# A change to a kernel

A Trainium2 kernel in raw Bass. Each change is traced through the code before it is run; then its result is given, and at the end why.

## The inputs

From the reference program:

~~~python
kernel_name = 'mk_hybrid_d1_jaxref_r4_891d67'
~~~

The reference program's inputs, by name, type and shape:

~~~text
L0_attn_a_x: float32 [8, 512, 256]
L0_attn_a_w_qkv: float32 [256, 3072]
L0_attn_a_w_out: float32 [1024, 256]
L0_attn_a_b_out: float32 [256]
L0_attn_b_w_aq: float32 [256, 8, 128]
L0_attn_b_w_ak: float32 [256, 8, 128]
L0_attn_b_w_av: float32 [256, 8, 128]
L0_attn_b_w_ao: float32 [8, 128, 256]
L0_ffn_norm_w: float32 [256]
L0_ffn_gate_w: float32 [8, 256]
L0_ffn_gate_b: float32 [8]
L0_ffn_mlp1_w: float32 [8, 512, 256]
L0_ffn_mlp1_b: float32 [8, 512]
L0_ffn_mlp2_w: float32 [8, 256, 256]
L0_ffn_mlp2_b: float32 [8, 256]
~~~

## The kernel

This version passes the check below. Parts that the changes do not touch are left out, as marked.

~~~python
from contextlib import ExitStack
from math import log2
import numpy as np
import concourse.bass as bass
from concourse import mybir
F32 = mybir.dt.float32
F32R = mybir.dt.float32r
I32 = mybir.dt.int32
U32 = mybir.dt.uint32
ALU = mybir.AluOpType
ACT = mybir.ActivationFunctionType
AX = mybir.AxisListType.X
NB, N, D = 8, 512, 256
TT = N // 128
NT = NB * TT
E, HID = 8, 256
NS = 2 * NT + E - 1
NSP = 72
WIDE = 1280
OFF = [0, 128, 384, 768]
PTO = [0, 512, 1024, 896]
LIMIT, ALPHA = 7.0, 1.702
C_ID, C_IOTA, C_TRI, C_P, C_TOK, C_I8 = 0, 128, 256, 384, 385, 417
C_N = 432
class Sem:
    def __init__(self, h, step):
        self.h, self.step, self.n = h, step, 0
    def tick(self):
        self.n += self.step
        return (self, self.n)
class Queue:
    def __init__(self):
        self.items, self.waited = [], {}
    def wait(self, *tokens):
        for t in tokens:
            if t is None:
                continue
            if isinstance(t, list):
                self.wait(*t)
                continue
            s, v = t
            if self.waited.get(id(s), 0) < v:
                self.waited[id(s)] = v
                self.items.append(lambda e, s=s, v=v: e.wait_ge(s.h, v))
    def go(self, fn, *tokens, sig=None):
        self.wait(*tokens)
        if sig is None:
            self.items.append(fn)
            return None
        t = sig.tick()
        self.items.append(lambda e: fn(e).then_inc(sig.h, sig.step))
        return t
    def play(self, e):
        for f in self.items:
            f(e)
def program(nc, T):
    ctx = ExitStack()
    PE, AC, DV, PO, SP = Queue(), Queue(), Queue(), Queue(), Queue()
    sems = {}
    def S(name, step=1):
        if name not in sems:
            sems[name] = Sem(ctx.enter_context(nc.semaphore(name)), step)
        return sems[name]
    def dma(dst, src, name, *tokens):
        return SP.go(lambda e: e.dma_start(dst, src), *tokens, sig=S(name, 16))
    def dram(name, shape):
        return nc.dram_tensor(name, shape, F32).ap()
    with ctx:
        def sb(name, shape, dt=F32, c=ctx):
            return c.enter_context(nc.sbuf_tensor(name, shape, dt))
        bank = [ctx.enter_context(nc.psum_tensor(f"bank{i}", [128, 512], F32)) for i in range(8)]
# ... lines 72 to 77 left out
        bout = sb("bout", [128, D])
# ... lines 79 to 81 left out
        mhalf = sb("mhalf", [128, TT])
        stage = sb("stage", [128, 2, 512])
# ... lines 84 to 91 left out
        WO = sb("WO", [128, 8, D])
# ... lines 93 to 100 left out
        etab = sb("etab", [1, NSP], I32)
        t_cst = [dma(cst[:], T["c_cst"], "d_cst"), dma(bout[:], T["b_out"].partition_broadcast(128), "d_cst")]
        t_cst = t_cst[-1]
        t_mh = DV.go(lambda e: e.memset(mhalf[:], -0.5), sig=S("v_mh"))
        for q in (PE, AC, DV, PO):
            q.wait(t_cst)
        PO.wait(t_mh)
        def bias_rows():
            braw = stage[:, 0, 0:48]
            t = dma(braw, T["mlp_b"], "d_b0")
            t_bh = AC.go(lambda e: e.copy(bh[:], braw), t, sig=S("a_bh"))
            t_bl = DV.go(lambda e: e.tensor_tensor(bl[:], braw, bh[:].bitcast(F32), ALU.subtract), t_bh, t, sig=S("v_bl"))
            dma(bD[0].rearrange("(p n) -> p n", p=128), bh[:].bitcast(F32), "d_b1", t_bh)
            dma(bD[1].rearrange("(p n) -> p n", p=128), bl[:].bitcast(F32), "d_b1", t_bl)
        wsplit, t_raw, wo_free, t_gw = {}, {}, {}, []
        def load_raw(ph, last_proj):
            return [[dma(raw1[:, 4 * i:4 * i + 4], T["w1"][:, 4 * i:4 * i + 4], f"d_raw{ph}{i}", last_proj)
                     for i in range(2)], dma(raw2, T["w2"].rearrange("p x k n -> p (x k n)"), f"d_raw{ph}2", last_proj)]
        def split_weights(ph, slots, free, extra):
            parts = [(c, kc) for c in (0, 2, 4, 1, 3, 5) for kc in range(2)]
            loaded, ns = [], len(slots)
            def load(n):
                c, kc = parts[n]
                loaded.append(dma(slots[n % ns], T["qkv"][ph][:, kc, c * 512:(c + 1) * 512], f"d_st{ph}_{n % ns}",
                                  free[n % ns], extra))
            for n in range(ns):
                load(n)
            yield
            for n, (c, kc) in enumerate(parts):
                k = n % ns
                cs = slice(c * 512, (c + 1) * 512)
                t = loaded[n]
                a = AC.go(lambda e, k=k, kc=kc, cs=cs: e.copy(Wh[:, kc, cs], slots[k]), t, extra, sig=S("a_whi"))
                b = DV.go(lambda e, k=k, kc=kc, cs=cs: e.tensor_tensor(
                    Wl[:, kc, cs], slots[k], Wh[:, kc, cs].bitcast(F32), ALU.subtract), a, t, extra, sig=S("v_wlo"))
                free[k] = [a, b]
                if n + ns < len(parts):
                    load(n + ns)
                wsplit[(ph, c)] = [a, b]
                yield
        def attention(ph, start, t_prev):
            A = ph == 0
            HU = 2 if A else 1
            KD = 64 if A else 128
            NU = NB * 8
            c = ExitStack()
            def b(name, shape, dt=F32):
                return sb(f"{name}_{ph}", shape, dt, c)
            with c:
                tab = b("tab", [128, 16, 512]) if A else b("tab", [128, 3, 512])
                NX = 2 if A else 3
                X = b("X", [128, NX, TT, D])
                xn = b("xn", [128, TT, D])
                xTh = b("xTh", [128, 2, 512], F32R)
                xTl = b("xTl", [128, 2, 512], F32R)
                Qh, Ql, Kh, Kl = (b(f"q{i}", [128, 2, 512], F32R) for i in range(4))
                V = b("V", [128, 2, TT, 512])
                NP = 3 if A else 2
                P = b("P", [128, NP, WIDE])
                PT = b("PT", [128, 2, WIDE])
                OT = b("OT", [128, 8, 512])
                mx = b("mx", [128, NP, 4])
                nm = b("nm", [128, NP, 4])
                rs = b("rs", [128, NP, 4])
                rc = b("rc", [128, NP, 4])
                sts = b("st", [128, 2, TT, 6])
                mvs = b("mv", [128, 2, TT, 2])
                ves = b("ve", [128, 2, TT])
                rstds = b("rstd", [128, 2, TT])
                xs = b("xs", [128, TT, D])
                hh = b("hh", [128, TT, D])
                hT = b("hT", [128, 2, 512])
                ss = b("ss", [128, TT])
                r2 = b("r2", [128, TT])
                lg = b("lg", [128, TT, E])
                v8 = b("v8", [128, TT, E])
                i8 = b("i8", [128, TT, E], U32)
                if8 = b("if8", [128, TT, E])
                dv = b("dv", [128, TT])
                if A:
                    xl = xn
                else:
                    xl = b("xl", [128, TT, D])
                    rp = b("rp", [128, 2, 2, 512])
                    rf = b("rf", [128, 2, 512])
                    yg = b("yg", [128, 4, 2, D])
                jobs = []
                k0 = dma(X[:, 0], T["x"][0].rearrange("(t p) d -> p t d", p=128), "d_x0") if A else None
                if A:
                    weights = split_weights(0, [OT[:, i] for i in range(8)], [None] * 8, None)
                    next(weights)
                    t_tab = [dma(tab[:, 4 * i:4 * i + 4], T["tab"][ph][:, 4 * i:4 * i + 4], f"d_tab{i}", start)
                             for i in range(4)]
                    dma(nw[:], T["norm_w"].partition_broadcast(128), "d_gw")
                    dma(gw[:], T["gate_wT"], "d_gw")
                    t_gw.append(dma(gb[:], T["gate_b"].partition_broadcast(128), "d_gw"))
                    wo_free[0] = dma(WO[:], T["wo"][0], "d_wo0")
                else:
                    t_tab = [dma(tab[:], T["tab"][ph], "d_tab", start)]
                t_wo = wo_free[0]
                if start:
                    for q in (PE, AC, DV, PO):
                        q.wait(start)
                t_x, t_xT, xT_used = {}, {}, [None]
                t_q, t_v, qk_used, v_used = {}, {}, {}, {}
                p_ready, p_exp, p_used = {}, {}, {}
                pt_ready, pt_used, ot_used = {}, {}, {}
                bank_free = {i: None for i in range(8)}
                t_y, t_xpre = {}, {}
                B_Q, B_S, B_T, B_O, B_M = (0, 1), (2, 3), (4, 5), 6, 7
                cnt = {"s": 0, "t": 0}
                def tick(n=1):
                    while jobs and n:
                        n -= 1
                        if next(jobs[0], jobs) is jobs:
                            jobs.pop(0)
                def need(what, key):
                    while key not in what:
                        tick()
                def load_x(bt):
                    k = bt % NX
                    free = t_y.get(bt - NX)
                    if A and bt == 0:
                        t_x[bt] = k0
                        return
                    if A:
                        t_x[bt] = dma(X[:, k], T["x"][bt].rearrange("(t p) d -> p t d", p=128), f"d_x{k}", free)
                        return
                    prev = rD[0].rearrange("(b t p) d -> b p t d", p=128, t=TT)
                    tx = dma(X[:, k], prev[bt], f"d_x{k}", free)
                    for t in range(TT):
                        g = bt * TT + t
                        yield
                        a = DV.go(lambda e, k=k, t=t, g=g: e.scalar_tensor_tensor(
                            X[:, k, t], yg[:, t, 0], w1[:, g:g + 1], X[:, k, t], ALU.mult, ALU.add), tx, t_yg[g],
                            sig=S("v_cb"))
                        yg_free[t] = DV.go(lambda e, k=k, t=t, g=g: e.scalar_tensor_tensor(
                            X[:, k, t], yg[:, t, 1], w2[:, g:g + 1], X[:, k, t], ALU.mult, ALU.add), a, sig=S("v_cb"))
                    t_x[bt] = yg_free[TT - 1]
                t_yg, yg_free = {}, [None] * TT
                def gather_y(bt):
                    for t in range(TT):
                        g = bt * TT + t
                        for j in range(2):
                            t_yg[g] = PO.go(lambda e, t=t, j=j, g=g: e.indirect_dma_start(
                                yg[:, t, j, :], None, yD[0], bass.IndirectOffsetOnAxis(ap=dI[:, j, g:g + 1], axis=0)),
                                yg_free[t], t_prev, sig=S(f"d_yg{t}", 16))
                            yield
                def norm(w, src, dst, ready, free):
                    st, mv, ve, rstd = sts[:, w], mvs[:, w], ves[:, w], rstds[:, w]
                    ts = None
                    for t in range(TT):
                        ts = DV.go(lambda e, t=t: e.bn_stats(st[:, t], src(t)), ready, sig=S("v_st"))
                        if t % 2:
                            yield
                    for t in range(TT):
                        ta = DV.go(lambda e, t=t: e.bn_aggr(mv[:, t], st[:, t]), ts, sig=S("v_ag"))
                    tp = PO.go(lambda e: e.tensor_scalar(ve, mv[:, :, 1], 1e-5, None, ALU.add), ta, sig=S("p_ve"))
                    tp = PO.go(lambda e: e.tensor_tensor(rstd, ve, mhalf[:], ALU.pow), tp, sig=S("p_rs"))
                    for _ in range(5 if A else 4):
                        yield
                    for t in range(TT):
                        tn = DV.go(lambda e, t=t: e.tensor_scalar(dst[:, t], src(t), mv[:, t, 0:1], rstd[:, t:t + 1],
                                                                  ALU.subtract, ALU.mult), tp, free, sig=S("v_xn"))
                        if t % 2:
                            yield
                    return tn
                t_xn, xn_used, xl_used = {}, [None], [None]
                def pre(bt):
                    k = bt % NX
                    tn = yield from norm(0, lambda t: X[:, k, t], xn, t_x[bt], xn_used[0])
                    t_xpre[bt] = tn
                    if A:
                        for t in range(TT):
                            t_xpre[bt] = PO.go(lambda e, t=t: e.tensor_tensor(X[:, k, t], X[:, k, t], bout[:], ALU.add),
                                               tn, sig=S("p_xb"))
                    t_xn[bt] = tn
                def transpose4(src, kc, ready):
                    for t in range(TT):
                        tp = PE.go(lambda e, t=t: e.transpose(bank[B_M][:, t * 128:(t + 1) * 128],
                                                             src[:, t, kc * 128:(kc + 1) * 128], ident),
                                   ready, bank_free[B_M], sig=S("m_tr") if t == TT - 1 else None)
                    return tp
                def xpose(bt, kc):
                    need(t_xn, bt)
                    tp = transpose4(xn, kc, t_xn[bt])
                    if kc == 1:
                        xn_used[0] = tp
                    a = AC.go(lambda e: e.copy(xTh[:, kc], bank[B_M][:]), tp, xT_used[0], sig=S("a_xT"))
                    v = DV.go(lambda e: e.tensor_tensor(xTl[:, kc], bank[B_M][:], xTh[:, kc].bitcast(F32),
                                                        ALU.subtract), a, xT_used[0], sig=S("v_xT"))
                    bank_free[B_M] = [v]
                    t_xT[bt] = [a, v]
                def mm3(out, lh, ll, rh, rl, first, last, sig, *tok):
                    PE.go(lambda e: e.matmul(out, lh, rh, start=first, stop=False), *tok)
                    PE.go(lambda e: e.matmul(out, lh, rl, start=False, stop=False))
                    return PE.go(lambda e: e.matmul(out, ll, rh, start=False, stop=last), sig=sig if last else None)
                def proj_v(u, ts4):
                    bt, p = divmod(u, 8)
# ... lines 300 to 302 left out
                    for t in ts4:
                        bk = bank[B_Q[t % 2]]
                        ts = slice(t * 128, (t + 1) * 128)
                        for kc in range(2):
                            tp = mm3(bk[:], xTh[:, kc, ts], xTl[:, kc, ts], Wh[:, kc, c0:c0 + 512],
                                     Wl[:, kc, c0:c0 + 512], kc == 0, kc == 1, S("m_v"), wsplit[(ph, 4 + p // 4)], t_xT[bt],
                                     bank_free[B_Q[t % 2]])
                        if A:
                            a = DV.go(lambda e, t=t, bk=bk: e.tensor_copy(V[:, vk, t], bk[:]), tp, v_used.get(g - 2),
                                      sig=S("v_v"))
                        else:
                            a = AC.go(lambda e, t=t, bk=bk: e.copy(V[:, vk, t], bk[:]), tp, v_used.get(g - 2),
                                      sig=S("a_v"))
                        bank_free[B_Q[t % 2]] = [a]
                        t_v.setdefault(g, []).append(a)
                    xT_used[0] = tp
                def proj_qk(u, j, later=False):
                    bt, p = divmod(u, 8)
                    k = u % 2
                    H, L = ((Qh, Ql), (Kh, Kl))[j]
                    bk = bank[B_Q[j]]
                    c0 = j * 1024 + p * 128
                    for kc in range(2):
                        tp = mm3(bk[:], Wh[:, kc, c0:c0 + 128], Wl[:, kc, c0:c0 + 128], xTh[:, kc], xTl[:, kc],
                                 kc == 0, kc == 1, S("m_qk"), wsplit[(ph, 2 * j + p // 4)], t_xT[bt], bank_free[B_Q[j]])
                    xT_used[0] = tp
                    used = qk_used.get(u - 2)
                    t_q.setdefault(u, [])
                    if A:
                        a = AC.go(lambda e: e.copy(H[:, k], bk[:]), tp, used, sig=S("a_qk"))
                        def low():
                            v = DV.go(lambda e: e.tensor_tensor(L[:, k], bk[:], H[:, k].bitcast(F32), ALU.subtract), a,
                                      used, sig=S("v_qk"))
                            bank_free[B_Q[j]] = [v]
                            t_q[u].extend([a, v])
                        lows.append(low)
                        return
                    rj = rp[:, j]
                    def rope():
                        DV.go(lambda e: e.tensor_tensor(rj[:, 0], bk[:], tab[:, 1], ALU.mult), tp, rope_free[j],
                              sig=S("v_rp"))
                        DV.go(lambda e: e.tensor_tensor(rj[0:64, 1], bk[64:128, :], tab[64:128, 2], ALU.mult),
                              sig=S("v_rp"))
                        v = DV.go(lambda e: e.tensor_tensor(rj[64:128, 1], bk[0:64, :], tab[0:64, 2], ALU.mult),
                                  sig=S("v_rp"))
                        bank_free[B_Q[j]] = [v]
                        g = PO.go(lambda e: e.tensor_tensor(rf[:, j], rj[:, 0], rj[:, 1], ALU.add), v, rf_free[j],
                                  sig=S("p_rf"))
                        rope_free[j] = rope_done[j] = g
                    if j and later:
                        lows.append(rope)
                    else:
                        rope()
                def proj(u, early=lambda: None, later=False):
                    if u % 4 == 0:
                        early()
                        proj_v(u, range(TT))
                    proj_qk(u, 0)
                    tick()
                    if u % 4:
                        early()
                    proj_qk(u, 1, later)
                rope_done = [None, None]
                def rope_split(u):
                    k = u % 2
                    for j, (H, L) in enumerate(((Qh, Ql), (Kh, Kl))):
                        used = qk_used.get(u - 2)
                        a = AC.go(lambda e, H=H, j=j: e.copy(H[:, k], rf[:, j]), rope_done[j], used, sig=S("a_qk"))
                        l = PO.go(lambda e, H=H, L=L, j=j: e.tensor_tensor(
                            L[:, k], rf[:, j], H[:, k].bitcast(F32), ALU.subtract), a, used, sig=S("p_lo"))
                        rf_free[j] = [a, l]
                        t_q[u] += [a, l]
                rope_free, rf_free = [None, None], [None, None]
                def scores(h, between=()):
                    between = list(between)
                    u, hl = divmod(h, HU)
                    k = u % 2
                    r = slice(64 * hl, 64 * hl + 64) if A else slice(0, 128)
                    pb = h % NP
                    tb = tab[:, h % 16] if A else tab[:, 0]
                    for t in reversed(range(TT)):
                        s = B_S[cnt["s"] % 2]
                        cnt["s"] += 1
                        w = (t + 1) * 128
                        ts = slice(t * 128, w)
                        tp = mm3(bank[s][:, 0:w], Qh[r, k, ts], Ql[r, k, ts], Kh[r, k, 0:w], Kl[r, k, 0:w],
                                 True, True, S("m_s"), t_q[u], bank_free[s])
                        v = DV.go(lambda e, s=s, w=w, t=t: e.tensor_tensor_reduce(
                            out=P[:, pb, OFF[t]:OFF[t] + w], in0=bank[s][:, 0:w], in1=tb[:, 512 - w:512], scale=1.0,
                            scalar=-3e38, op0=ALU.add, op1=ALU.max, accum_out=mx[:, pb, t:t + 1]),
                            tp, t_tab[h % 16 // 4 if A else 0], p_used.get(h - NP), sig=S("v_mx"))
                        bank_free[s] = [v]
                        if lows and h > 1 and t == (1 if A else 3):
                            lows.pop(0)()
                        if between:
                            between.pop(0)()
                        tick()
                    qk_used[u] = tp
                    sc = 0.125 if A else 1.0 / 128
                    t_nm[h] = DV.go(lambda e: e.tensor_scalar(nm[:, pb], mx[:, pb], -sc, None, ALU.mult), v, sig=S("v_nm"))
                t_nm, lows = {}, []
                def exps(h):
                    pb = h % NP
                    sc = 0.125 if A else 1.0 / 128
                    for t in range(TT):
                        ps = P[:, pb, OFF[t]:OFF[t] + (t + 1) * 128]
                        a = AC.go(lambda e, ps=ps, t=t: e.activation(ps, ps, ACT.Exp, bias=nm[:, pb, t:t + 1], scale=sc,
                                                                     accum_out=rs[:, pb, t:t + 1]), t_nm[h], sig=S("a_exp"))
                    p_exp[h] = a
                def scale(h):
                    pb = h % NP
                    r = DV.go(lambda e: e.reciprocal(rc[:, pb], rs[:, pb]), p_exp[h], sig=S("v_rc"))
                    for t in range(TT):
                        ps = P[:, pb, OFF[t]:OFF[t] + (t + 1) * 128]
                        v = DV.go(lambda e, ps=ps, t=t: e.tensor_scalar(ps, ps, rc[:, pb, t:t + 1], None, ALU.mult),
                                  r, sig=S("v_sc"))
                    p_ready[h] = v
                def flip(h):
                    pb = h % NP
                    pt = h % 2
                    pt_ready[h] = []
                    def part(cs):
                        s = B_T[cnt["t"] % 2]
                        cnt["t"] += 1
                        at = 0
                        for cc in cs:
                            for t in range(cc, TT):
                                lastone = cc == cs[-1] and t == TT - 1
                                tp = PE.go(lambda e, at=at, s=s, t=t, cc=cc: e.transpose(
                                    bank[s][:, at:at + 128], P[:, pb, OFF[t] + cc * 128:OFF[t] + cc * 128 + 128], ident),
                                    p_ready[h], bank_free[s], sig=S("m_t") if lastone else None)
                                at += 128
                        dst = PT[:, pt, PTO[cs[0]]:PTO[cs[0]] + at]
                        x = AC.go(lambda e: e.copy(dst, bank[s][:, 0:at]), tp, pt_used.get(h - 2), sig=S("a_pt"))
                        bank_free[s] = [x]
                        p_used[h] = tp
                        pt_ready[h].append(x)
                    return [lambda cs=cs: part(cs) for cs in ((0,), (1, 3), (2,))]
                def attend(u):
                    bt, p = divmod(u, 8)
                    g = u // 4
                    vk = g % 2
                    o = bank[B_O]
                    for cc in range(TT):
                        for hl in range(HU):
                            h = u * HU + hl
                            col = (u % 4) * 128 + hl * 64
                            w = 512 - cc * 128
                            out = o[64 * hl:64 * hl + 64, cc * 128:512] if A else o[:, cc * 128:512]
                            lastone = cc == TT - 1 and hl == HU - 1
                            tp = PE.go(lambda e, out=out, cc=cc, col=col, h=h, w=w: e.matmul(
                                out, V[:, vk, cc, col:col + KD], PT[:, h % 2, PTO[cc]:PTO[cc] + w],
                                start=cc == 0, stop=cc == TT - 1), pt_ready[h], t_v[g], bank_free[B_O],
                                sig=S("m_o") if lastone else None)
                    for hl in range(HU):
                        pt_used[u * HU + hl] = tp
                    if u % 4 == 3:
                        v_used[g] = tp
                    a = AC.go(lambda e: e.copy(OT[:, p], o[:]), tp, ot_used.get(bt - 1), sig=S("a_o"))
                    bank_free[B_O] = [a]
                    t_ot[(bt, p)] = a
                t_ot = {}
                t_x1 = {}
                def outproj(bt, half):
                    for t2 in range(2):
                        t = half * 2 + t2
                        for ch in range(8):
                            tp = PE.go(lambda e, t=t, t2=t2, ch=ch: e.matmul(
                                bank[B_M][:, t2 * 256:t2 * 256 + 256], OT[:, ch, t * 128:(t + 1) * 128], WO[:, ch],
                                start=ch == 0, stop=ch == 7), t_ot[(bt, ch)], t_wo, bank_free[B_M],
                                sig=S("m_y") if t2 == 1 and ch == 7 else None)
                    if half == 1:
                        ot_used[bt] = tp
                    add_x(bt, half, tp)
                def add_x(bt, half, tp):
                    k = bt % NX
                    v = DV.go(lambda e: e.tensor_tensor(X[:, k, 2 * half:2 * half + 2], bank[B_M][:].rearrange(
                        "p (t d) -> p t d", t=2), X[:, k, 2 * half:2 * half + 2], ALU.add), tp, t_xpre[bt], sig=S("v_x1"))
                    bank_free[B_M] = [v]
                    if half:
                        t_x1[bt] = v
                hold = {"hh": None, "xs": None, "xl": None, "hT": None, "lg": None}
                t_hh = {}
                def gate_norm(bt):
                    k = bt % NX
                    tn = yield from norm(1, lambda t: X[:, k, t], xl, t_x1[bt], (xn_used if A else xl_used)[0])
                    for t in range(TT):
                        ta = AC.go(lambda e, t=t: e.activation(xs[:, t], xl[:, t], ACT.Square,
                                                               accum_out=ss[:, t:t + 1]), tn, hold["xs"], sig=S("a_ss"))
                    tg = PO.go(lambda e: e.tensor_scalar(ves[:, 1], ss[:], 1.0 / D, float(np.finfo(np.float32).eps),
                                                         ALU.mult, ALU.add), ta, sig=S("p_v2"))
                    tg = PO.go(lambda e: e.tensor_tensor(r2[:], ves[:, 1], mhalf[:], ALU.pow), tg, sig=S("p_r2"))
                    for _ in range(6 if A else 3):
                        yield
                    yield
                    for t in range(TT):
                        th = DV.go(lambda e, t=t: e.scalar_tensor_tensor(hh[:, t], xl[:, t], r2[:, t:t + 1], nw[:],
                                                                         ALU.mult, ALU.mult), tg, hold["hh"], t_gw, sig=S("v_h"))
                        if t % 2:
                            yield
                    tx = PO.go(lambda e: e.tensor_tensor(xs[:], X[:, k], xl[:], ALU.add), ta, tn, sig=S("p_xs"))
                    (xn_used if A else xl_used)[0] = [th, tx]
                    t_y[bt] = [tx]
                    dh = dma(hD[ph].rearrange("(b t p) d -> b p t d", p=128, t=TT)[bt], hh[:], "d_h", th)
                    dx = dma(rD[ph].rearrange("(b t p) d -> b p t d", p=128, t=TT)[bt], xs[:], "d_r", tx)
                    hold["xs"] = [dx]
                    hold["hh"] = [dh]
                    t_hh[bt] = th
                t_hT = {}
                def gate_flip(bt, kc):
                    need(t_hh, bt)
                    tp = transpose4(hh, kc, t_hh[bt])
                    a = AC.go(lambda e: e.copy(hT[:, kc], bank[B_M][:]), tp, hold["hT"], sig=S("a_hT"))
                    bank_free[B_M] = [a]
                    t_hT[bt] = a
                    if kc == 1:
                        hold["hh"] = hold["hh"] + [tp]
                def gate_top(bt):
                    for t in range(TT):
                        for kc in range(2):
                            tp = PE.go(lambda e, t=t, kc=kc: e.matmul(
                                bank[B_M][:, t * E:(t + 1) * E], hT[:, kc, t * 128:(t + 1) * 128], gw[:, kc],
                                start=kc == 0, stop=kc == 1), t_hT[bt], t_gw, bank_free[B_M],
                                sig=S("m_lg") if t == TT - 1 and kc == 1 else None)
                    hold["hT"] = tp
                    v = DV.go(lambda e: e.tensor_tensor(lg[:], bank[B_M][:, 0:TT * E].rearrange("p (t k) -> p t k", k=E),
                                                        gb[:].rearrange("p (a k) -> p a k", a=1).broadcast_to(
                                                            [128, TT, E]), ALU.add), tp, t_gw, hold["lg"], sig=S("v_lg"))
                    bank_free[B_M] = [v]
                    jobs.insert(0, top(bt, v))
                def top(bt, v):
# ... lines 534 to 553 left out
                    v6 = DV.go(lambda e: e.tensor_tensor(w2[:, g0:g0 + TT], w1[:, g0:g0 + TT], dv[:], ALU.mult), v5,
                               sig=S("v_w"))
                    hold["lg"] = v6
                    t_M[bt] = m
                t_M = {}
                if not A:
                    jobs.append(gather_y(0))
                jobs.append(load_x(0))
                jobs.append(pre(0))
                xpose(0, 0)
                xpose(0, 1)
                if A:
                    for _ in range(6):
                        next(weights)
                proj(0)
                if not A:
                    rope_split(0)
                while lows:
                    lows.pop(0)()
                proj(1)
                while lows:
                    lows.pop(0)()
                for h in range(HU):
                    scores(h)
                    exps(h)
                if A:
                    for _ in weights:
                        pass
                    bias_rows()
                    proj_qk(2, 0)
                else:
                    rope_split(1)
                for h in range(HU):
                    scale(h)
                PF = 2 if A else 3
                for u in range(NU):
                    bt, p = divmod(u, 8)
                    nx = bt + 1 < NB
                    if A and p == 2 and nx:
                        jobs.append(load_x(bt + 1))
                    if not A and bt >= 1:
                        if p == 0:
                            outproj(bt - 1, 0)
                        elif p == PF + 1:
                            gate_top(bt - 1)
                    for hl in range(HU):
                        h = u * HU + hl
                        n = h + HU
                        more = [lambda: xpose(bt + 1, 1)] if A and p == 5 and hl == 1 and nx else []
                        if n < NU * HU:
                            fl = flip(h)
                            scores(n, fl[:1] + more + fl[1:])
                        else:
                            for f in flip(h):
                                f()
                        if not A:
                            tick()
                            if u >= 1 and u + 2 < NU:
                                rope_split(u + 2)
                        if n < NU * HU:
                            exps(n)
                        if A and HU <= n - 1 < NU * HU:
                            scale(n - 1)
                        if A and u % 4 == 2 and u + 2 < NU:
                            proj_v(u + 2, (2 * hl, 2 * hl + 1))
                        if A and u + 2 + hl < NU:
                            proj_qk(u + 2 + hl, 1 - hl)
                        if A and p == 5 and hl == 0 and nx:
                            xpose(bt + 1, 0)
                        if A and p == 0 and bt >= 1:
                            outproj(bt - 1, hl)
                        if A and p == PF and bt >= 1 and hl == 0:
                            gate_flip(bt - 1, 0)
                    if not A and p == 0 and bt >= 1:
                        outproj(bt - 1, 1)
                    if p == 0 and bt >= 1:
                        jobs.insert(0, gate_norm(bt - 1))
                    if not A and u == 0:
                        jobs += [gather_y(1), load_x(1), pre(1)]
                    if not A and bt >= 1 and p == PF:
                        gate_flip(bt - 1, 0)
                    if u == 0 and not A:
                        proj(2)
                        rope_split(2)
                    early = (lambda: scale(n)) if not A and n < NU * HU else (lambda: None)
                    if A:
                        pass
                    elif u + 3 < NU:
                        proj(u + 3, early)
                    else:
                        early()
                    if bt >= 1:
                        if p == PF:
                            gate_flip(bt - 1, 1)
                        elif A and p == PF + 1:
                            gate_top(bt - 1)
                    if A and p == 2 and nx:
                        jobs.append(pre(bt + 1))
                    if not A and p == 4 and nx:
                        xpose(bt + 1, 0)
                    if u == (NU - 3 if A else NU - 4):
                        t_raw[ph] = load_raw(ph, xT_used[0])
                    if A:
                        tick()
                    attend(u)
                    tick()
                    if not A and p == 4 and nx:
                        xpose(bt + 1, 1)
                    if not A and p == 5 and bt + 2 < NB:
                        jobs += [gather_y(bt + 2), load_x(bt + 2), pre(bt + 2)]
                bt = NB - 1
                outproj(bt, 0)
                outproj(bt, 1)
                jobs.append(gate_norm(bt))
                gate_flip(bt, 0)
                gate_flip(bt, 1)
                gate_top(bt)
                need(t_M, bt)
                t_M = t_M[bt]
            ends = [S(n) for n in sems if n[0] in "mavpd"]
            return [(s, s.n) for s in ends if s.n], t_M
        def experts(ph, t_end, t_M, last):
            c = ExitStack()
            def b(name, shape, dt=F32):
                return sb(f"{name}f_{ph}", shape, dt, c)
            with c:
                W1h = b("W1h", [128, E, 2, 512], F32R)
                W1l = b("W1l", [128, E, 2, 512], F32R)
                W2 = b("W2", [128, E, 2, D])
                BR = b("BR", [2, E * 768], F32R)
# ... lines 684 to 702 left out
                G = b("G", [128, 4, D])
# ... lines 704 to 710 left out
                AT = b("AT", [128, 2, 2, 128])
                Y = b("Y", [128, 2, D])
# ... lines 713 to 762 left out
                def collect(x, y):
                    nonlocal n1
                    k, n = n1 % 6, n1
                    ob_free[k] = PE.go(lambda e: e.matmul(bank[2][:, 0:NSP], ob[:, k], oa[:, k], start=n == 0,
                                                          stop=n == 2 * NT - 1), x, y, sig=S("r_id"))
                    n1 += 1
                def by_scalar(g, t_ab):
                    t, j = divmod(g, 2)
                    k, a = n1 % 6, g // 2 % 8
                    x = AC.go(lambda e: e.activation(ob[:, k], ab[:, a], ACT.Relu, scale=ntok[:, t:t + 1], bias=tokc[t]),
                              t_ab, t_nt, ob_free[k], sig=S("r_oc"))
                    ab_used[a] = x
                    y = DV.go(lambda e: e.tensor_scalar(oa[:, k], cst[:, C_IOTA:C_IOTA + NSP], fa[:, j, t:t + 1], None,
                                                        ALU.is_equal), v2, ob_free[k], sig=S("r_oa"))
                    collect(x, y)
                def by_vector(g):
                    t, j = divmod(g, 2)
                    k = n1 % 6
                    x = DV.go(lambda e: e.tensor_scalar(ob[:, k], cst[:, C_IOTA:C_IOTA + 128], fb[:, j, t:t + 1], None,
                                                        ALU.is_equal), v2, ob_free[k], sig=S("r_ob"))
                    y = DV.go(lambda e: e.tensor_scalar(oa[:, k], cst[:, C_IOTA:C_IOTA + NSP], fa[:, j, t:t + 1], tokc[t],
                                                        ALU.is_equal, ALU.mult), v2, ob_free[k], sig=S("r_oa"))
                    collect(x, y)
# ... lines 786 to 816 left out
                def gather(a):
                    t_g[a] = PO.go(lambda e: e.indirect_dma_start(G[:, a % 4], None, hD[ph], bass.IndirectOffsetOnAxis(
                        ap=idx[:, a:a + 1], axis=0)), t_idx, g_free.get(a - 4), sig=S(f"d_g{a % 4}", 16))
# ... lines 820 to 833 left out
                def up(a):
                    k = a % 2
                    bk = bank[B1[k]]
                    PE.wait(t_et, tw, tbr, von2, t_xt[a], bf[B1[k]])
                    def f(e):
                        r = e.value_load(etab[0:1, a:a + 1], min_val=0, max_val=E - 1)
                        ex = bass.ds(r, 1)
                        bias = BR[:, 0:E * 512].rearrange("q (x n) -> q x n", x=E)
                        e.matmul(bk[:], on2[:], bias[:, ex].rearrange("q x n -> q (x n)"), start=True, stop=False)
                        for kc in range(2):
                            wh = W1h[:, ex, kc].rearrange("p x n -> p (x n)")
                            wl = W1l[:, ex, kc].rearrange("p x n -> p (x n)")
                            e.matmul(bk[:], XTh[:, k, kc], wh, start=False, stop=False)
                            e.matmul(bk[:], XTh[:, k, kc], wl, start=False, stop=False)
                            i = e.matmul(bk[:], XTl[:, k, kc], wh, start=False, stop=kc == 1)
                        return i
# ... lines 850 to 865 left out
                def flip_a(a):
                    k = a % 2
                    bk = bank[BA[k]]
                    for kc in range(2):
                        tp = PE.go(lambda e, kc=kc: e.transpose(bk[:, kc * 128:(kc + 1) * 128],
                                                               ac[:, k, kc * 128:(kc + 1) * 128], ident),
                                   t_ac[a], bf[BA[k]], sig=S("f_a") if kc else None)
                    at_free[a] = tp
                    src = bk[:, 0:256].rearrange("p (a b) -> p a b", a=2)
                    x = AC.go(lambda e: e.copy(AT[:, k], src), tp, t_dn.get(a - 2), sig=S("a_at"))
                    bf[BA[k]] = [x]
                    t_at[a] = x
                t_dn = {}
                def down(a):
                    k = a % 2
                    bk = bank[BY[k]]
                    PE.wait(tw2, t_at[a], bf[BY[k]])
                    def f(e):
                        r = e.value_load(etab[0:1, a:a + 1], min_val=0, max_val=E - 1)
                        ex = bass.ds(r, 1)
                        bias = BR[:, E * 512:E * 768].rearrange("q (x n) -> q x n", x=E)
                        e.matmul(bk[:, 0:D], on2[:], bias[:, ex].rearrange("q x n -> q (x n)"), start=True, stop=False)
                        for kc in range(2):
                            i = e.matmul(bk[:, 0:D], AT[:, k, kc], W2[:, ex, kc].rearrange("p x n -> p (x n)"),
                                         start=False, stop=kc == 1)
                        return i
# ... lines 892 to 917 left out
                if last:
# ... lines 919 to 935 left out
                    SP.wait(o_free)
                    AC.wait(o_free)
            ends = [(s, s.n) for n, s in sems.items() if s.n]
            return ends, t_yd
# ... lines 940 to 945 left out
        def _(e):
            SP.play(e)
        @block.scalar
        def _(e):
            AC.play(e)
        @block.vector
        def _(e):
            DV.play(e)
        @block.gpsimd
        def _(e):
            PO.play(e)
        @block.tensor
        def _(e):
            PE.play(e)
# ... lines 960 to 973 left out
    seen = (c[None, :] - 384) <= p[:, None]
# ... lines 975 to 985 left out
def kernel(**inputs):
# ... lines 987 to 991 left out
    def rows(w):
        k = w.shape[0] // 128
        return _np.ascontiguousarray(w.reshape(k, 128, -1).transpose(1, 0, 2))
# ... lines 995 to 1012 left out
    for name, a in arrays.items():
        a = _np.ascontiguousarray(a)
        feed[f"in_{name}"] = a
        t[name] = nc.dram_tensor(f"in_{name}", a.shape, _mybir.dt.from_np(a.dtype), kind="ExternalInput").ap()
    t["out"] = nc.dram_tensor("out_0", (NB, N, D), F32, kind="ExternalOutput").ap()
# ... lines 1018 to 1024 left out
~~~

## The check

Each version is built for the chip and then run in the instruction-level simulator with its race detector on. The run must end, and the outputs must be finite and agree with the reference within bounds. A version can fail by a data race, a semaphore race, a deadlock, NaN or inf, wrong values, a read of memory that it has not written, or a refusal by the build. The simulator fills memory that was never written with NaN and refuses most reads of bytes that still belong to an earlier tile. The race detector takes semaphore waits and drains, with what follows from them, as order. Queue order serves between TensorE's matmuls and transposes, except in the row-tile case below; on another engine it does not order a compute instruction's write after an earlier compute instruction's read, whatever the distance. It also counts as data races, when nothing orders them, two engines on one PSUM bank and 32-partition quadrant, reads included; two matmuls from different row tiles of one tiling mode into one bank and quadrant; and two Pool instructions in which different Q7 cores both read or both write the same 16 partitions, the cores being counted from each operand's start partition. A wait on an engine's compute instruction covers its earlier compute instructions. Most reads of SBUF or PSUM bytes last written under another tensor's name are refused, padding included.

## Change 1, to the kernel above

~~~diff
--- before.py
+++ after.py
@@ -112,6 +112,7 @@
             t_bl = DV.go(lambda e: e.tensor_tensor(bl[:], braw, bh[:].bitcast(F32), ALU.subtract), t_bh, t, sig=S("v_bl"))
             dma(bD[0].rearrange("(p n) -> p n", p=128), bh[:].bitcast(F32), "d_b1", t_bh)
             dma(bD[1].rearrange("(p n) -> p n", p=128), bl[:].bitcast(F32), "d_b1", t_bl)
+            return [t_bh, t_bl]
         wsplit, t_raw, wo_free, t_gw = {}, {}, {}, []
         def load_raw(ph, last_proj):
             return [[dma(raw1[:, 4 * i:4 * i + 4], T["w1"][:, 4 * i:4 * i + 4], f"d_raw{ph}{i}", last_proj)
@@ -153,7 +154,11 @@
                 xn = b("xn", [128, TT, D])
                 xTh = b("xTh", [128, 2, 512], F32R)
                 xTl = b("xTl", [128, 2, 512], F32R)
-                Qh, Ql, Kh, Kl = (b(f"q{i}", [128, 2, 512], F32R) for i in range(4))
+                if A:
+                    QS, KS = (b(f"q{i}", [128, 2, 2, 512], F32R) for i in range(2))
+                    KL = b("q2", [128, 2, 512], F32R)
+                else:
+                    Qh, Ql, Kh, Kl = (b(f"q{i}", [128, 2, 512], F32R) for i in range(4))
                 V = b("V", [128, 2, TT, 512])
                 NP = 3 if A else 2
                 P = b("P", [128, NP, WIDE])
@@ -169,7 +174,7 @@
                 rstds = b("rstd", [128, 2, TT])
                 xs = b("xs", [128, TT, D])
                 hh = b("hh", [128, TT, D])
-                hT = b("hT", [128, 2, 512])
+                hT = stage
                 ss = b("ss", [128, TT])
                 r2 = b("r2", [128, TT])
                 lg = b("lg", [128, TT, E])
@@ -185,6 +190,12 @@
                     rf = b("rf", [128, 2, 512])
                     yg = b("yg", [128, 4, 2, D])
                 jobs = []
+                p_last = [None]
+                def pool(fn, *tokens, sig):
+                    t = PO.go(fn, p_last[0], *tokens, sig=sig)
+                    if A:
+                        p_last[0] = t
+                    return t
                 k0 = dma(X[:, 0], T["x"][0].rearrange("(t p) d -> p t d", p=128), "d_x0") if A else None
                 if A:
                     weights = split_weights(0, [OT[:, i] for i in range(8)], [None] * 8, None)
@@ -255,8 +266,8 @@
                             yield
                     for t in range(TT):
                         ta = DV.go(lambda e, t=t: e.bn_aggr(mv[:, t], st[:, t]), ts, sig=S("v_ag"))
-                    tp = PO.go(lambda e: e.tensor_scalar(ve, mv[:, :, 1], 1e-5, None, ALU.add), ta, sig=S("p_ve"))
-                    tp = PO.go(lambda e: e.tensor_tensor(rstd, ve, mhalf[:], ALU.pow), tp, sig=S("p_rs"))
+                    tp = pool(lambda e: e.tensor_scalar(ve, mv[:, :, 1], 1e-5, None, ALU.add), ta, sig=S("p_ve"))
+                    tp = pool(lambda e: e.tensor_tensor(rstd, ve, mhalf[:], ALU.pow), tp, sig=S("p_rs"))
                     for _ in range(5 if A else 4):
                         yield
                     for t in range(TT):
@@ -272,7 +283,7 @@
                     t_xpre[bt] = tn
                     if A:
                         for t in range(TT):
-                            t_xpre[bt] = PO.go(lambda e, t=t: e.tensor_tensor(X[:, k, t], X[:, k, t], bout[:], ALU.add),
+                            t_xpre[bt] = pool(lambda e, t=t: e.tensor_tensor(X[:, k, t], X[:, k, t], bout[:], ALU.add),
                                                tn, sig=S("p_xb"))
                     t_xn[bt] = tn
                 def transpose4(src, kc, ready):
@@ -319,7 +330,6 @@
                 def proj_qk(u, j, later=False):
                     bt, p = divmod(u, 8)
                     k = u % 2
-                    H, L = ((Qh, Ql), (Kh, Kl))[j]
                     bk = bank[B_Q[j]]
                     c0 = j * 1024 + p * 128
                     for kc in range(2):
@@ -329,13 +339,20 @@
                     used = qk_used.get(u - 2)
                     t_q.setdefault(u, [])
                     if A:
-                        a = AC.go(lambda e: e.copy(H[:, k], bk[:]), tp, used, sig=S("a_qk"))
-                        def low():
-                            v = DV.go(lambda e: e.tensor_tensor(L[:, k], bk[:], H[:, k].bitcast(F32), ALU.subtract), a,
-                                      used, sig=S("v_qk"))
-                            bank_free[B_Q[j]] = [v]
-                            t_q[u].extend([a, v])
-                        lows.append(low)
+                        for hl in range(2):
+                            own, other = (slice(64 * i, 64 * i + 64) for i in (hl, 1 - hl))
+                            H = (QS, KS)[j][own, k, hl]
+                            a = AC.go(lambda e, H=H, own=own: e.copy(H, bk[own, :]), tp, used, sig=S("a_qk"))
+                            if j:
+                                t_q[u].append(pool(lambda e, H=H, other=other, hl=hl: e.tensor_copy(
+                                    KS[other, k, hl], H.bitcast(F32)), a, used, sig=S("p_kd")))
+                            def low(H=H, own=own, other=other, hl=hl, a=a):
+                                L = KL[own, k] if j else QS[other, k, hl]
+                                v = DV.go(lambda e: e.tensor_tensor(L, bk[own, :], H.bitcast(F32), ALU.subtract), a,
+                                          used, sig=S("v_qk"))
+                                bank_free[B_Q[j]] = [v]
+                                t_q[u].extend([a, v])
+                            lows.append(low)
                         return
                     rj = rp[:, j]
                     def rope():
@@ -346,7 +363,7 @@
                         v = DV.go(lambda e: e.tensor_tensor(rj[64:128, 1], bk[0:64, :], tab[0:64, 2], ALU.mult),
                                   sig=S("v_rp"))
                         bank_free[B_Q[j]] = [v]
-                        g = PO.go(lambda e: e.tensor_tensor(rf[:, j], rj[:, 0], rj[:, 1], ALU.add), v, rf_free[j],
+                        g = pool(lambda e: e.tensor_tensor(rf[:, j], rj[:, 0], rj[:, 1], ALU.add), v, rf_free[j],
                                   sig=S("p_rf"))
                         rope_free[j] = rope_done[j] = g
                     if j and later:
@@ -368,7 +385,7 @@
                     for j, (H, L) in enumerate(((Qh, Ql), (Kh, Kl))):
                         used = qk_used.get(u - 2)
                         a = AC.go(lambda e, H=H, j=j: e.copy(H[:, k], rf[:, j]), rope_done[j], used, sig=S("a_qk"))
-                        l = PO.go(lambda e, H=H, L=L, j=j: e.tensor_tensor(
+                        l = pool(lambda e, H=H, L=L, j=j: e.tensor_tensor(
                             L[:, k], rf[:, j], H[:, k].bitcast(F32), ALU.subtract), a, used, sig=S("p_lo"))
                         rf_free[j] = [a, l]
                         t_q[u] += [a, l]
@@ -385,14 +402,20 @@
                         cnt["s"] += 1
                         w = (t + 1) * 128
                         ts = slice(t * 128, w)
-                        tp = mm3(bank[s][:, 0:w], Qh[r, k, ts], Ql[r, k, ts], Kh[r, k, 0:w], Kl[r, k, 0:w],
-                                 True, True, S("m_s"), t_q[u], bank_free[s])
+                        if A:
+                            PE.go(lambda e, s=s, w=w, ts=ts: e.matmul(bank[s][:, 0:w], QS[:, k, hl, ts], KS[:, k, hl, 0:w],
+                                                                      start=True, stop=False), t_q[u], bank_free[s])
+                            tp = PE.go(lambda e, s=s, w=w, ts=ts: e.matmul(
+                                bank[s][:, 0:w], QS[r, k, hl, ts], KL[r, k, 0:w], start=False, stop=True), sig=S("m_s"))
+                        else:
+                            tp = mm3(bank[s][:, 0:w], Qh[r, k, ts], Ql[r, k, ts], Kh[r, k, 0:w], Kl[r, k, 0:w],
+                                     True, True, S("m_s"), t_q[u], bank_free[s])
                         v = DV.go(lambda e, s=s, w=w, t=t: e.tensor_tensor_reduce(
                             out=P[:, pb, OFF[t]:OFF[t] + w], in0=bank[s][:, 0:w], in1=tb[:, 512 - w:512], scale=1.0,
                             scalar=-3e38, op0=ALU.add, op1=ALU.max, accum_out=mx[:, pb, t:t + 1]),
                             tp, t_tab[h % 16 // 4 if A else 0], p_used.get(h - NP), sig=S("v_mx"))
                         bank_free[s] = [v]
-                        if lows and h > 1 and t == (1 if A else 3):
+                        if lows and h > 1 and t in (2, 1):
                             lows.pop(0)()
                         if between:
                             between.pop(0)()
@@ -489,9 +512,9 @@
                     for t in range(TT):
                         ta = AC.go(lambda e, t=t: e.activation(xs[:, t], xl[:, t], ACT.Square,
                                                                accum_out=ss[:, t:t + 1]), tn, hold["xs"], sig=S("a_ss"))
-                    tg = PO.go(lambda e: e.tensor_scalar(ves[:, 1], ss[:], 1.0 / D, float(np.finfo(np.float32).eps),
+                    tg = pool(lambda e: e.tensor_scalar(ves[:, 1], ss[:], 1.0 / D, float(np.finfo(np.float32).eps),
                                                          ALU.mult, ALU.add), ta, sig=S("p_v2"))
-                    tg = PO.go(lambda e: e.tensor_tensor(r2[:], ves[:, 1], mhalf[:], ALU.pow), tg, sig=S("p_r2"))
+                    tg = pool(lambda e: e.tensor_tensor(r2[:], ves[:, 1], mhalf[:], ALU.pow), tg, sig=S("p_r2"))
                     for _ in range(6 if A else 3):
                         yield
                     yield
@@ -500,7 +523,7 @@
                                                                          ALU.mult, ALU.mult), tg, hold["hh"], t_gw, sig=S("v_h"))
                         if t % 2:
                             yield
-                    tx = PO.go(lambda e: e.tensor_tensor(xs[:], X[:, k], xl[:], ALU.add), ta, tn, sig=S("p_xs"))
+                    tx = pool(lambda e: e.tensor_tensor(xs[:], X[:, k], xl[:], ALU.add), ta, tn, sig=S("p_xs"))
                     (xn_used if A else xl_used)[0] = [th, tx]
                     t_y[bt] = [tx]
                     dh = dma(hD[ph].rearrange("(b t p) d -> b p t d", p=128, t=TT)[bt], hh[:], "d_h", th)
@@ -579,7 +602,7 @@
                 if A:
                     for _ in weights:
                         pass
-                    bias_rows()
+                    hold["hT"] = bias_rows()
                     proj_qk(2, 0)
                 else:
                     rope_split(1)
@@ -599,7 +622,7 @@
                     for hl in range(HU):
                         h = u * HU + hl
                         n = h + HU
-                        more = [lambda: xpose(bt + 1, 1)] if A and p == 5 and hl == 1 and nx else []
+                        more = [lambda: xpose(bt + 1, 1)] if p == 5 and hl == HU - 1 and nx else []
                         if n < NU * HU:
                             fl = flip(h)
                             scores(n, fl[:1] + more + fl[1:])
@@ -649,8 +672,6 @@
                             gate_top(bt - 1)
                     if A and p == 2 and nx:
                         jobs.append(pre(bt + 1))
-                    if not A and p == 4 and nx:
-                        xpose(bt + 1, 0)
                     if u == (NU - 3 if A else NU - 4):
                         t_raw[ph] = load_raw(ph, xT_used[0])
                     if A:
@@ -658,7 +679,7 @@
                     attend(u)
                     tick()
                     if not A and p == 4 and nx:
-                        xpose(bt + 1, 1)
+                        xpose(bt + 1, 0)
                     if not A and p == 5 and bt + 2 < NB:
                         jobs += [gather_y(bt + 2), load_x(bt + 2), pre(bt + 2)]
                 bt = NB - 1
~~~

### Trace

1. The hunks in order.
- `bias_rows` now returns `[t_bh, t_bl]`.
- Phase 0 gets `QS, KS` of [128,2,2,512] and `KL` of [128,2,512], all F32R. Phase 1 keeps the four old tensors.
- `hT = stage` in both phases replaces an own 4 KiB tensor.
- `pool()` is a wrapper that, in phase 0, chains each Pool instruction to the previous one. It is applied in `norm`, `pre`, `rope`, `rope_split` and `gate_norm`.
- `proj_qk` in phase 0 makes half-partition copies, a Pool copy on `p_kd`, and two `low` closures per call.
- `scores` in phase 0 issues two matmuls per tile instead of three.
- `lows` are popped at t = 2 and t = 1.
- `hold["hT"] = bias_rows()`.
- In phase 1, `xpose(.,0)` moves to the end of p = 4 and `xpose(.,1)` moves into the scores at p = 5.

2. Space per partition in phase 0. The old q tensors took 4 × 4096 = 16384 bytes. The new ones take 8192 + 8192 + 4096 = 20480. The removed `hT` gives back 4096, so the net is zero. Phase 1 shrinks by 4096. No growth.

3. Does the product still hold? For hl = 0, own = 0:64. ACT writes `QS[0:64,k,0]` = Qh, and `low` writes `QS[64:128,k,0]` = Q − Qh. `KS[0:64,k,0]` = Kh, and Pool copies it to `KS[64:128,k,0]`. The K=128 matmul gives Qh·Kh + Ql·Kh. The second uses `QS[r, k, hl, ts]` and `KL[r, k, 0:w]`, Qh·Kl. For hl = 1 the halves swap: own = 64:128, and r = 64:128 matches `KL[own, k]`. These are the same three terms as `mm3`. Every partition of `QS`, `KS` and `KL` that is read has a writer under that name.

4. Are the operands legal? `low` reads PSUM at partition 0 or 64 and one SBUF input, and writes another half. The phase 1 `rope` line `rj[64:128, 1], bk[0:64, :]` already crosses halves this way. Only one input is in SBUF, so the different-quadrant hang cannot arise. Pool touches only SBUF, and writes F32R as `rope_split` does.

5. PSUM bank sharing. ACT's hl = 1 copy reads `bk[64:128]` (quadrants 2 and 3) while DVE's `low` for hl = 0 may read `bk[0:64]` (quadrants 0 and 1). The Trainium skill's PSUM page says different quadrants of one bank may be used at once. Each `low` waits for its own half's `a`. Closed by `a` being bound per half through `a=a`.

6. Is the bank released too early? `bank_free[B_Q[j]]` holds the first `low`'s token until the second is traced. First trips: `proj(0)` pushes 4 lows and all are drained, and the same for `proj(1)`. `proj_qk(2, 0)` pushes 2. At u=0, hl=0, `scores(2)` pops both at t=2 and t=1, then `proj_qk(2, 1)` pushes 2, and `scores(3)` pops them. `proj_qk(3, 0)` then finds the bank 0 token of the second `low`. Middle trip, u=10 (u%4 = 2): `proj_v(12, (0,1))` comes after `scores(22)` has emptied `lows`. Last: K of unit 63 is pushed at u=61, hl=0 and popped in `scores(125)`, before `scores(126)` needs it. `v_qk` of the second `low` covers the first, and each waited on its ACT copy.

7. Is `t_q[u]` complete when PE waits? For unit 2 it collects Q's two a and v, then two `p_kd`, then K's a and v. The last are added in `scores(3)`. `scores(4)` is traced afterwards, so its first matmul waits for all of them. The second matmul follows in PE queue order.

8. Reuse of slot k. K(u+2) at hl=0 takes `qk_used[u]`, set by `scores(2u+1)` in the previous unit. Q(u+3) at hl=1 takes `qk_used[u+1]`, set by `scores(2u+3)` just traced. For `proj_qk(2,0)`, `scores(1)` has been traced. Could ACT overwrite `KS[own]` while Pool still reads it for the older unit? That unit's matmul waited on `p_kd`, and ACT waits on `m_s`, so the read is ordered first. DVE's read of `H` is ordered the same way through `v_qk`.

9. Pool cores. The copy from partitions 0:64 to 64:128 makes core 0 write 64-79, which core 4 writes in other Pool instructions. An ordering between consecutive instructions excludes the race. `PO.go(fn, p_last[0], *tokens, sig=sig)` gives one: every printed phase 0 Pool compute instruction goes through it, so each waits on its predecessor's semaphore. Phase 1 has no such crossed copy and keeps its old order. `top` is partly left out; no Pool instruction is printed in it. At the phase end, `n[0] in "mavpd"` includes `p_kd`.

10. Row tiles in one bank. The group is a K=128 matmul, then a K=64 one at rows 0 or 64. Is this a row-tile conflict? The check names different row tiles of one tiling mode, and here the modes differ. `up` in the passing kernel already puts a 2-row `on2` matmul and then K=128 matmuls into one bank with no wait between. Groups of hl = 0 and hl = 1 reuse a bank only through `bank_free[s]`, a DVE token. The first has `start=True` over columns 0:w of all four quadrants, and the second accumulates there.

11. `stage` as `hT`. Its earlier user in view is `braw`: written by DMA, read by ACT (`a_bh`) and DVE (`v_bl`). `gate_flip`'s copy waits on `hold["hT"]`, now both tokens, and the list is unpacked by `Queue.wait`. Later `gate_top` sets it to `m_lg`. Both kc halves are written before `gate_top` reads them. In phase 1 the start wait precedes any use, with `hold["hT"]` None. Whether hidden expert lines load into `stage` is not visible. The phase end tokens include `m_lg` and `a_hT`, and the expert end list covers every semaphore.

12. The moved phase 1 transposes. At p=4, `proj(u+3)` is the old batch's p=7 projection, traced before `xpose(bt+1, 0)`, so `xT_used[0]` is the last reader. At p=5, `between` holds 3 flips plus `xpose(bt+1, 1)`, four entries for four trips. `proj(u+3)` for the new batch follows, with `t_xT[bt+1]` from both halves (same semaphores, later counts). `pre(bt+2)` is appended after this `xpose`, so its `xn_used[0]` is the kc = 1 transpose token. `gate_top` at the start of p=4 shares bank 6 only through `bank_free[B_M]`.

13. `lows` in phase 1: `proj` is always called with `later=False`, so the list is empty and the changed pop condition has no effect.

14. Deadlock. Each token is made before the instruction that waits for it is traced, `p_last` included, and each queue follows trace order. The trace order is thus a valid execution order. `p_kd` is incremented by Pool only, and `v_qk` by DVE only.

15. Weighing. No fault follows from the printed lines. The riskiest new access is the Pool copy across partition halves, closed by the `p_last` chain and by `p_kd` in `t_q[u]`. The remaining doubts are the unseen users of `stage` and of Pool in `top`, and the mixed row sizes in one bank. The forecast is a pass.

Verdict before the run: it passes the check (chance of passing: 84 in 100).

### Result

The version passed the check.

## Why change 1 passed

A near version failed with a data race:

~~~text
RaceCondition: Serialization hazard (Pool instruction with Q7 core 4 writing SBUF partitions 64-79 then Pool instruction with Q7 core 0 writing SBUF partitions 64-79): the earlier instruction is Pool instruction #11 and engine Pool is only synchronized with Pool instructions through #7 when the current instruction issues; two Q7 cores both reading, or both writing, the same 16 SBUF partitions at the same time can corrupt data and hang the Pool engine (seen on trn2 hardware). Make the Pool engine wait for the earlier instruction's completion before it issues the current one.
Earlier instruction:
[cut]
~~~

From that version to this one (the hunks that bear on the fault; 5 others are left out):

~~~diff
--- before.py
+++ after.py
@@ -191,4 +191,10 @@
                     yg = b("yg", [128, 4, 2, D])
                 jobs = []
+                p_last = [None]
+                def pool(fn, *tokens, sig):
+                    t = PO.go(fn, p_last[0], *tokens, sig=sig)
+                    if A:
+                        p_last[0] = t
+                    return t
                 k0 = dma(X[:, 0], T["x"][0].rearrange("(t p) d -> p t d", p=128), "d_x0") if A else None
                 if A:
@@ -278,5 +284,5 @@
                     if A:
                         for t in range(TT):
-                            t_xpre[bt] = PO.go(lambda e, t=t: e.tensor_tensor(X[:, k, t], X[:, k, t], bout[:], ALU.add),
+                            t_xpre[bt] = pool(lambda e, t=t: e.tensor_tensor(X[:, k, t], X[:, k, t], bout[:], ALU.add),
                                                tn, sig=S("p_xb"))
                     t_xn[bt] = tn
@@ -339,5 +345,5 @@
                             a = AC.go(lambda e, H=H, own=own: e.copy(H, bk[own, :]), tp, used, sig=S("a_qk"))
                             if j:
-                                t_q[u].append(PO.go(lambda e, H=H, other=other, hl=hl: e.tensor_copy(
+                                t_q[u].append(pool(lambda e, H=H, other=other, hl=hl: e.tensor_copy(
                                     KS[other, k, hl], H.bitcast(F32)), a, used, sig=S("p_kd")))
                             def low(H=H, own=own, other=other, hl=hl, a=a):
~~~

The riskiest new access is the Pool copy `KS[other, k, hl], H.bitcast(F32)`. For hl = 0 its output starts at partition 64, so Q7 core 0 writes partitions 64-79. In a Pool instruction over all 128 partitions, core 4 writes them. The deciding rule is in the check and the message: two cores must not both write the same 16 partitions unless a wait of Pool or an explicit drain covers the earlier instruction. The Trainium skill's GPSIMD page adds that consecutive Pool instructions are no barrier between cores.

`t = PO.go(fn, p_last[0], *tokens, sig=sig)` supplies that wait for every printed phase 0 Pool compute instruction.

The near version used plain `PO.go`. Its first copy waited on ACT's `a`, which follows the matmuls, `t_xT` and `t_xn[bt] = tn`. `tn` depends on `p_rs` but not on the four `X[:, k, t], X[:, k, t], bout[:]` adds queued after it. The message fits: Pool was synchronized through #7 and the earlier instruction was #11, a gap of four. So the pair is likely the last `p_xb` add, with core 4, and the hl = 0 copy, with core 0. Before the change those adds were equally uncovered, but no printed phase 0 Pool instruction started at partition 64.

The trace in hindsight. The forecast was right. Step 9 decided it: it counted the cores from the operand's start, found core 0 against core 4 on 64-79, and closed on the `p_last` chain; the near version's message names that same pair of cores.

Two details are false. Step 4 says `low` "writes another half"; that holds only for Q, since for K the target is `KL[own, k]`, the same half, as step 3 has it. Step 12 says `gate_top` shares bank 6 through `bank_free[B_M]`; `B_M` is bank 7, and bank 6 is `B_O`. The ordering argument there is unaffected.

Open doubts that the result settles for the checker: Pool use in the left-out lines of `top` (steps 9 and 15), unseen users of `stage` (step 11), and the K=128 matmul followed by a K=64 one in one bank (step 10, which leaned partly on `up`). Behaviour on a chip: not run.

To carry over. When a Pool instruction whose operand starts at a partition other than 0 is added among full-height Pool instructions, count the Q7 cores from each start, and check that a semaphore wait or a drain covers every earlier Pool instruction in which a different core also reads, or also writes, the same 16 partitions, including side work such as the `p_xb` adds that the new data chain does not pass through.
